# Gated cross-attention followed by a per-batch top-two mixture-of-experts feed-forward layer

A Trainium2 kernel in raw Bass, and a series of changes to it. Each change is traced through the code, then its result is given.

The five engines run separate instruction streams that are ordered only by counting semaphores. After attention over `NT` = 16 tiles, the feed-forward part loops over `B` = 2 batches, `TOP` = 2 expert slots, `NCH` = 2 chunks and `NF` feature blocks. The tensor engine puts first-layer sums into `ps` banks 4 to 7, the scalar engine applies Gelu, the vector engine splits the result into `h_hi` and `h_lo`, and `second_layer` accumulates into banks 0 to 3. The scalar engine then copies the batch's sums into `oT`, the tensor engine transposes them tile by tile into banks 4 to 7, and the vector engine adds them to `xt`. Several semaphores receive an initial credit (`FREE_BANKS`, `FREE_GELS`, `FREE_SPLITS`, `FREE_SUM`), so a wait that is to be met by completed work alone must add the same credit.

## The inputs

The reference program's inputs, by name, type and shape:

~~~text
x: float32 [2, 1024, 256]
ctx_1024: float32 [2, 64, 256]
g_xattn: float32 [1]
g_ffn: float32 [1]
L0_xattn_Wq: float32 [256, 1024]
L0_xattn_Wk: float32 [256, 1024]
L0_xattn_Wv: float32 [256, 1024]
L0_xattn_Wo: float32 [1024, 256]
L0_xattn_bo: float32 [256]
L0_ffn_gate_w: float32 [256, 8]
L0_ffn_w1: float32 [8, 256, 1024]
L0_ffn_b1: float32 [8, 1024]
L0_ffn_w2: float32 [8, 1024, 256]
L0_ffn_b2: float32 [8, 256]
~~~

## The kernel

This version passes the check below. Parts that the changes do not touch are left out, as marked.

~~~python
import concourse.bass as bass
from concourse import mybir
from contextlib import ExitStack
def gated_cross_attention_moe_kernel(nc, x, ctx_tokens, g_xattn, g_ffn, Wq, Wk, Wv, Wo, bo,
                                     gate_w, w1, b1, w2, b2, out):
    f32 = mybir.dt.float32
    f32r = mybir.dt.float32r
    u32 = mybir.dt.uint32
    ALU = mybir.AluOpType
    ACT = mybir.ActivationFunctionType
    AX = mybir.AxisListType.X
    ds = bass.ds
    P = 128
    B, S, D = x.shape
    M = ctx_tokens.shape[1]
    HD = Wq.shape[1]
    DH = 64
    H = HD // DH
    E, _, F = w1.shape
    TOP = 2
    NT = B * S // P
    TB = S // P
    KD = D // P
    NP = HD // P
    NF = F // P
    HM = H * M
    CH = 512
    NCH = S // CH
    BANK = 512
    NQ = B * TOP
    SCALE = DH ** -0.5
    EPS = 1e-5
    LEAD, LAG = 2, 3
    assert 2 * DH == P and 2 * M == P and B * M == P and TOP == 2 and NCH == 2 and KD == 2
    xf = x.rearrange("b s d -> (b s) d")
    cursor = [(nc.sbuf_base + 63) // 64 * 64]
    def place(name, shape, dtype=f32, at=None):
        size = 4
        for n in shape[1:]:
            size *= n
        offset = cursor[0] if at is None else at[0]
        t = nc.alloc_sbuf_tensor_at(name, shape, dtype, offset=offset)
        (cursor if at is None else at)[0] = offset + (size + 31) // 32 * 32
        return t
# ... lines 45 to 71 left out
    iota_row = place("iota_row", [1, E])
    b1sel = place("b1sel", [P, NF, NQ])
    b2sel = place("b2sel", [P, KD, B])
    swt = place("swt", [P, NQ])
# ... lines 76 to 87 left out
    stage_w1 = [place("stage_w1_0", [P, KD, F], at=first2)]
    stage_w2 = [place("stage_w2_0", [P, NF, D], at=first2)]
    w1_hi = [place("w1_hi_0", [P, KD, F], f32r, at=first2)]
    w1_lo = [place("w1_lo_0", [P, KD, F], f32r, at=first2)]
    w2_hi = [place("w2_hi_0", [P, NF, D], f32r, at=first2)]
    w2_lo = [place("w2_lo_0", [P, NF, D], f32r, at=first2)]
    oT = place("oT", [P, KD, S], at=first2)
    second = [max(first[0], first2[0])]
    second2 = [second[0]]
    a_hi = place("a_hi", [P, KD, B * HM], f32r, at=second)
    a_lo = place("a_lo", [P, KD, B * HM], f32r, at=second)
    vw = place("vw", [P, B * NP, 2 * D], f32r, at=second)
    sx = place("sx", [P, 2, HM], at=second)
    third = [second[0]]
    pT_hi = place("pT_hi", [P, 2, NP, P], f32r, at=second)
    pT_lo = place("pT_lo", [P, 2, NP, P], f32r, at=second)
    xT_hi = place("xT_hi", [P, 2, KD, P], f32r, at=second)
    xT_lo = place("xT_lo", [P, 2, KD, P], f32r, at=second)
    xn = place("xn", [P, 2, D], at=second)
    stage_w1.append(place("stage_w1_1", [P, KD, F], at=second2))
    stage_w2.append(place("stage_w2_1", [P, NF, D], at=second2))
    w1_hi.append(place("w1_hi_1", [P, KD, F], f32r, at=second2))
    w1_lo.append(place("w1_lo_1", [P, KD, F], f32r, at=second2))
    w2_hi.append(place("w2_hi_1", [P, NF, D], f32r, at=second2))
    w2_lo.append(place("w2_lo_1", [P, NF, D], f32r, at=second2))
    gel = place("gel", [P, 2, CH], at=second2)
    h_hi = place("h_hi", [P, 4, CH], f32r, at=second2)
    h_lo = place("h_lo", [P, 4, CH], f32r, at=third)
    b1_sb = place("b1_sb", [E, F], at=third)
    b2_sb = place("b2_sb", [E, D], at=third)
    assert second2[0] <= third[0] and third[0] <= second[0]
    def as_f32(ap):
        return ap.bitcast(f32)
    stack = ExitStack()
    with stack:
        ps = stack.enter_context(nc.psum_tensor("ps", [P, 8, BANK], f32))
        def sem(name):
            return stack.enter_context(nc.semaphore(name))
        ld_ctx, ld_wk, ld_wq, ld_wv, ld_wo = (sem("ld_" + n) for n in ("ctx", "wk", "wq", "wv", "wo"))
        ld_x = [sem(f"ld_x_{b}") for b in range(B)]
        ld_small, ld_b12 = sem("ld_small"), sem("ld_b12")
        ident_ready, zeros_ready, rows_ready = sem("ident_ready"), sem("zeros_ready"), sem("rows_ready")
        tanh_done, tgbo_ready = sem("tanh_done"), sem("tgbo_ready")
        grp_done, grp_act, grp_dve = sem("grp_done"), sem("grp_act"), sem("grp_dve")
        grp_hi = sem("grp_hi")
        stats_done, ve_ready, ln_done, rs_done, ln_step = (
            sem(n) for n in ("stats_done", "ve_ready", "ln_done", "rs_done", "ln_step"))
        ln_ready = sem("ln_ready")
        xn_ready, xb_ready, xT_done, xhi_ready, xlo_ready = (
            sem(n) for n in ("xn_ready", "xb_ready", "xT_done", "xhi_ready", "xlo_ready"))
        scores_done, max_done, sub_done, exp_done, sum_done, recip_done, mul_done = (
            sem(n) for n in ("scores_done", "max_done", "sub_done", "exp_done", "sum_done",
                             "recip_done", "mul_done"))
        pT_done, phi_ready, plo_ready, out_done, x1a_done, x1_done = (
            sem(n) for n in ("pT_done", "phi_ready", "plo_ready", "out_done", "x1a_done", "x1_done"))
        y_ready, yT_done, yhi_ready, ylo_ready = (
            sem(n) for n in ("y_ready", "yT_done", "yhi_ready", "ylo_ready"))
        rep_ready, logits_done, route_step, route_exp, hot_ready, hotT_done, hotT_ready, sel_done, sel_ready = (
            sem(n) for n in ("rep_ready", "logits_done", "route_step", "route_exp", "hot_ready",
                             "hotT_done", "hotT_ready", "sel_done", "sel_ready"))
        staged = [sem("staged_0"), sem("staged_1")]
        w_hi_done, w_lo_done = sem("w_hi_done"), sem("w_lo_done")
        h_done, gelu_done, hhi_ready, hlo_ready, w2_done = (
            sem(n) for n in ("h_done", "gelu_done", "hhi_ready", "hlo_ready", "w2_done"))
        FREE_BANKS, FREE_GELS, FREE_SPLITS = 4, 2, 4
        FREE_SUM = 1
        oT_ready, oTT_done, x2_done, stored = (
            sem(n) for n in ("oT_ready", "oTT_done", "x2_done", "stored"))
        groups = ([("ctxT", 0)] + [("kT", i) for i in range(2)] + [("wqT", i) for i in range(4)]
                  + [("A", i) for i in range(8)] + [("vT", i) for i in range(2)]
                  + [("VW", i) for i in range(8)])
        number = {g: n for n, g in enumerate(groups)}
        N_GRP = len(groups)
        reader = {}
        counts = {"act": 0, "dve": 0}
        for kind, i in groups:
            who = "act" if kind in ("kT", "wqT", "vT") and i % 2 == 0 else "dve"
            counts[who] += 1
            reader[(kind, i)] = (who, counts[who])
        def wait_group_read(eng, kind, i):
            who, n = reader[(kind, i)]
            eng.wait_ge(grp_act if who == "act" else grp_dve, n)
        STEPS = list(range(-LEAD, NT + LAG))
        LOOP0, LOOP1 = LAG + 1, NT - LEAD
        def run_steps(eng, step):
            for s in STEPS:
                if s < LOOP0:
                    step(s, s % 2)
            with eng.Fori(0, (LOOP1 - LOOP0) // 2) as i:
                step(LOOP0 + i * 2, 0)
                step(LOOP0 + 1 + i * 2, 1)
            for s in STEPS:
                if s >= LOOP1:
                    step(s, s % 2)
        def active(t):
            return not isinstance(t, int) or 0 <= t < NT
        def wait_pos(eng, s, v):
            if not isinstance(v, int) or v > 0:
                eng.wait_ge(s, v)
        block = stack.enter_context(nc.Block())
        @block.sync
        def _(sp):
            sp.dma_start(ctx_sb[:, :], ctx_tokens.rearrange("b m d -> (b m) d")).then_inc(ld_ctx, 16)
            sp.dma_start(wk_sb[:, :, :], Wk.rearrange("(k p) n -> p k n", p=P)).then_inc(ld_wk, 16)
            sp.dma_start(wq_sb[:, :, :], Wq.rearrange("(k p) n -> p k n", p=P)).then_inc(ld_wq, 16)
            sp.dma_start(wv_sb[:, :, :], Wv.rearrange("(k p) n -> p k n", p=P)).then_inc(ld_wv, 16)
            sp.dma_start(wo_sb[:, :, :], Wo.rearrange("(k p) n -> p k n", p=P)).then_inc(ld_wo, 16)
            sp.wait_ge(out_done, NT)
            sp.dma_start(b1_sb[:, :], b1).then_inc(ld_b12, 16)
            sp.dma_start(b2_sb[:, :], b2).then_inc(ld_b12, 16)
            sp.wait_ge(hot_ready, 1)
            for q in range(NQ):
                bq, slot = q // TOP, q % TOP
                e = sp.value_load(idx[0:1, bq * E + slot:bq * E + slot + 1], min_val=0, max_val=E - 1)
                if q >= TOP:
                    sp.wait_ge(w_lo_done, 2 + 2 * NCH * NF * (q - TOP))
                sp.dma_start(stage_w1[slot][:, :, :],
                             w1[ds(e, 1), :, :].rearrange("o (k p) n -> p (o k) n", p=P)).then_inc(staged[slot], 16)
                sp.dma_start(stage_w2[slot][:, :, :],
                             w2[ds(e, 1), :, :].rearrange("o (k p) n -> p (o k) n", p=P)).then_inc(staged[slot], 16)
            sp.wait_ge(w_lo_done, 2 + 2 * NCH * NF * TOP)
            sp.sem_inc(staged[0], 32)
            with sp.Fori(0, NT) as t:
                sp.wait_ge(x2_done, t + 1)
                sp.dma_start(out[ds(t * P, P), :],
                             xt[:, ds(t, 1), :].rearrange("p o d -> p (o d)")).then_inc(stored, 16)
            sp.wait_ge(stored, 16 * NT)
        @block.gpsimd
        def _(pool):
            nc.gpsimd.memset(ident[:, :], 0.0).then_inc(zeros_ready, 1)
            pool.wait_ge(zeros_ready, 1)
            nc.gpsimd.affine_select(out=ident[:, :], in_=ident[:, :], compare_op=ALU.not_equal, fill=1.0,
                                    base=0, pattern=[[-1, P]], channel_multiplier=1).then_inc(ident_ready, 1)
            nc.gpsimd.memset(kbd[:, :, :, :], 0.0).then_inc(zeros_ready, 1)
            nc.gpsimd.memset(vbd[:, :, :, :], 0.0).then_inc(zeros_ready, 1)
            nc.gpsimd.memset(ones_row[:, :], 1.0)
            for e in range(E):
                last = nc.gpsimd.memset(iota_row[:, e:e + 1], float(e))
            last.then_inc(rows_ready, 1)
            def step(s, par):
                t = s + LEAD
                if active(t):
                    if isinstance(t, int) and t == 0:
                        pool.wait_ge(tgbo_ready, 1)
                    pool.wait_ge(xn_ready, t + 1)
                    tile = xt[:, ds(t, 1), :].rearrange("p o d -> p (o d)")
                    nc.gpsimd.tensor_tensor(tile, tile, boB[:, :], ALU.add).then_inc(xb_ready, 1)
                t = s - 1
                if active(t):
                    q = (par - 1) % 2
                    pool.wait_ge(recip_done, t + 1)
                    pr = sx[:, q, :].rearrange("p (h m) -> p h m", m=M)
                    nc.gpsimd.tensor_tensor(pr, pr, rs[:, q, :].unsqueeze(2).broadcast_to([P, H, M]),
                                            ALU.mult).then_inc(mul_done, 1)
            run_steps(pool, step)
        @block.scalar
        def _(act):
            for b in range(B):
                act.dma_start(xt[:, b * TB:(b + 1) * TB, :],
                              xf[b * S:(b + 1) * S, :].rearrange("(t p) d -> p t d", p=P)).then_inc(ld_x[b], 16)
            act.dma_start(gg[:, 0:1], g_xattn.rearrange("(o n) -> o n", o=1).broadcast_to([P, 1])).then_inc(ld_small, 16)
            act.dma_start(gg[:, 1:2], g_ffn.rearrange("(o n) -> o n", o=1).broadcast_to([P, 1])).then_inc(ld_small, 16)
            act.dma_start(boB[:, :], bo.rearrange("(o n) -> o n", o=1).broadcast_to([P, D])).then_inc(ld_small, 16)
            act.dma_start(gate_sb[:, :, :], gate_w.rearrange("(k p) e -> p k e", p=P)).then_inc(ld_small, 16)
            act.wait_ge(ld_small, 64)
            nc.scalar.activation(tg[:, :], gg[:, :], ACT.Tanh).then_inc(tanh_done, 1)
            def rsqrt_guess(n):
                act.wait_ge(ve_ready, n)
                nc.scalar.activation(lnv[:, :], ve[:, :], ACT.Ln).then_inc(ln_done, 1)
                act.wait_ge(ln_done, n)
                nc.scalar.activation((rstd1 if n == 1 else rstd2)[:, :], lnv[:, :], ACT.Exp,
                                     scale=-0.5).then_inc(rs_done, 1)
            for kind, i in groups:
                n = number[(kind, i)]
                bank = ps[:, n % 8, :]
                if kind in ("kT", "vT") and i % 2 == 0:
                    act.wait_ge(grp_done, n + 1)
                    act.wait_ge(zeros_ready, 3)
                    dst = kbd if kind == "kT" else vbd
                    for h in range(2):
                        r = slice(h * DH, (h + 1) * DH)
                        last = nc.scalar.activation(
                            dst[r, 4 * i:4 * i + 4, :, h * M:(h + 1) * M],
                            bank[r, :].rearrange("p (m b j) -> p m b j", m=4, b=B), ACT.Copy,
                            scale=SCALE if kind == "kT" else 1.0)
                    last.then_inc(grp_act, 1)
                if kind == "wqT" and i % 2 == 0:
                    act.wait_ge(grp_done, n + 1)
                    nc.scalar.activation(wqT[:, 2 * i:2 * i + 2, :],
                                         bank.rearrange("p (m c) -> p m c", m=2), ACT.Copy).then_inc(grp_act, 1)
                if kind == "A":
                    act.wait_ge(grp_done, n + 1)
                    ct, mp = i // 4, i % 4
                    dst = a_hi[:, ct, :].rearrange("p (b m x) -> p m b x", b=B, x=P)[:, 2 * mp:2 * mp + 2, :, :]
                    nc.scalar.activation(dst, bank.rearrange("p (m b x) -> p m b x", m=2, b=B),
# ... lines 283 to 314 left out
                for par in range(2):
                    t = i * 2 + par
                    act.wait_ge(yT_done, t + 1)
                    for k in range(KD):
                        last = nc.scalar.activation(yT_hi[:, k, ds(t * P, P)], ps[:, 6 + par, k * P:(k + 1) * P],
                                                    ACT.Copy, accum_out=ysum[:, k, ds(t, 1)])
                    last.then_inc(yhi_ready, 1)
            act.wait_ge(route_step, 2)
            nc.scalar.activation(row[:, 2, :], row[:, 1, :], ACT.Exp).then_inc(route_exp, 1)
            act.wait_ge(staged[0], 32)
            act.wait_ge(sel_ready, 1)
            nc.scalar.activation(w1_hi[0][:, :, :], stage_w1[0][:, :, :], ACT.Copy).then_inc(w_hi_done, 1)
            nc.scalar.activation(w2_hi[0][:, :, :], stage_w2[0][:, :, :], ACT.Copy,
                                 scale=swt[:, 0:1]).then_inc(w_hi_done, 1)
            act.sem_inc(gelu_done, FREE_BANKS)
            with act.Fori(0, B) as b:
                for slot in range(TOP):
                    with act.Fori(0, NCH) as c:
                        for f in range(NF):
                            n = ((b * TOP + slot) * NCH + c) * NF + f
                            act.wait_ge(h_done, n + 1)
                            act.wait_ge(hlo_ready, n + 1)
                            nc.scalar.activation(gel[:, f % 2, :], ps[:, 4 + f % 4, :], ACT.Gelu,
                                                 bias=b1sel[:, f, ds(b * TOP + slot, 1)]).then_inc(gelu_done, 1)
                            nxt = 1 - slot
                            if f == 0:
                                act.wait_ge(w2_done, (b * TOP + slot) * NCH * NF + FREE_SPLITS)
                                act.wait_ge(staged[nxt], (b + 1 + slot) * 32)
                            nc.scalar.activation(w1_hi[nxt][:, ds(c, 1), f * P:(f + 1) * P],
                                                 stage_w1[nxt][:, ds(c, 1), f * P:(f + 1) * P],
                                                 ACT.Copy).then_inc(w_hi_done, 1)
                            sc = (b * TOP + slot + 1) if slot == 0 else b * 0 + (NQ // 2)
                            nc.scalar.activation(w2_hi[nxt][:, f, ds(c * P, P)],
                                                 stage_w2[nxt][:, f, ds(c * P, P)],
                                                 ACT.Copy, scale=swt[:, ds(sc, 1)]).then_inc(w_hi_done, 1)
                act.wait_ge(w2_done, (b + 1) * TOP * NCH * NF + FREE_SPLITS)
                act.wait_ge(oTT_done, b * TB + FREE_SUM)
                for c in range(NCH):
                    for d in range(KD):
                        nc.scalar.activation(oT[:, d, c * CH:(c + 1) * CH], ps[:, 2 * c + d, :], ACT.Identity,
                                             bias=b2sel[:, d, ds(b, 1)]).then_inc(oT_ready, 1)
        @block.vector
        def _(dve):
            def rstd_from(stats, mean, rstd, n):
                base = 7 * (n - 1)
                me, ce, mo, co = stats[:, :, 1], stats[:, :, 2], stats[:, :, 4], stats[:, :, 5]
                nc.vector.tensor_tensor(dm[:, :], me, mo, ALU.subtract).then_inc(ln_step, 1)
                nc.vector.tensor_tensor(mean[:, :], me, mo, ALU.add).then_inc(ln_step, 1)
                nc.vector.tensor_tensor(ve[:, :], ce, co, ALU.add).then_inc(ln_step, 1)
                dve.wait_ge(ln_step, base + 3)
                nc.vector.tensor_scalar(mean[:, :], mean[:, :], 0.5, None, ALU.mult)
                nc.vector.tensor_tensor(dm[:, :], dm[:, :], dm[:, :], ALU.mult)
                nc.vector.tensor_scalar(ve[:, :], ve[:, :], 1.0 / D, EPS, ALU.mult, ALU.add).then_inc(ln_step, 1)
                dve.wait_ge(ln_step, base + 4)
                nc.vector.scalar_tensor_tensor(ve[:, :], dm[:, :], 0.25, ve[:, :], ALU.mult, ALU.add).then_inc(ve_ready, 1)
                dve.wait_ge(ve_ready, n)
                dve.wait_ge(rs_done, n)
                nc.vector.scalar_tensor_tensor(nu[:, :], ve[:, :], -0.5, rstd[:, :], ALU.mult, ALU.mult).then_inc(ln_step, 1)
                dve.wait_ge(ln_step, base + 5)
                nc.vector.tensor_tensor(nu[:, :], nu[:, :], rstd[:, :], ALU.mult).then_inc(ln_step, 1)
                dve.wait_ge(ln_step, base + 6)
                nc.vector.scalar_tensor_tensor(rstd[:, :], nu[:, :], 1.5, rstd[:, :], ALU.add, ALU.mult).then_inc(ln_step, 1)
                dve.wait_ge(ln_step, base + 7)
            def x_stats(b):
                dve.wait_ge(ld_x[b], 16)
                with dve.Fori(b * TB, (b + 1) * TB) as t:
                    nc.vector.bn_stats(stats1[:, ds(t, 1), :].rearrange("p o s -> p (o s)"),
                                       xt[:, ds(t, 1), :].rearrange("p o d -> p (o d)")).then_inc(stats_done, 1)
            for kind, i in groups:
                n = number[(kind, i)]
                bank = ps[:, n % 8, :]
                if kind == "ctxT":
                    dve.wait_ge(grp_done, n + 1)
                    nc.vector.tensor_copy(ctxT[:, :, :], bank[:, 0:D].rearrange("p (k i) -> p k i", k=KD)).then_inc(grp_dve, 1)
                if kind in ("kT", "vT") and i % 2 == 1:
                    dve.wait_ge(grp_done, n + 1)
                    dve.wait_ge(zeros_ready, 3)
                    dst = kbd if kind == "kT" else vbd
                    for h in range(2):
                        r = slice(h * DH, (h + 1) * DH)
                        last = nc.vector.tensor_scalar(
                            dst[r, 4 * i:4 * i + 4, :, h * M:(h + 1) * M],
                            bank[r, :].rearrange("p (m b j) -> p m b j", m=4, b=B),
                            SCALE if kind == "kT" else 1.0, None, ALU.mult)
                    last.then_inc(grp_dve, 1)
                if kind == "wqT" and i % 2 == 1:
                    dve.wait_ge(grp_done, n + 1)
                    nc.vector.tensor_copy(wqT[:, 2 * i:2 * i + 2, :],
                                          bank.rearrange("p (m c) -> p m c", m=2)).then_inc(grp_dve, 1)
                if kind == "wqT" and i == 3:
                    for b in range(B):
                        x_stats(b)
                    dve.wait_ge(stats_done, NT)
                    rstd_from(stats1, mean1, rstd1, 1)
                if kind == "A":
                    ct, mp = i // 4, i % 4
                    view = [w[:, ct, :].rearrange("p (b m x) -> p m b x", b=B, x=P)[:, 2 * mp:2 * mp + 2, :, :]
                            for w in (a_hi, a_lo)]
                    dve.wait_ge(grp_hi, i + 1)
                    nc.vector.tensor_tensor(view[1], bank.rearrange("p (m b x) -> p m b x", m=2, b=B),
# ... lines 415 to 477 left out
            def y_tile(t, par):
                if not isinstance(t, int) or t >= 2:
                    dve.wait_ge(yT_done, t - 1)
                nc.vector.tensor_scalar(xn[:, par, :], xt[:, ds(t, 1), :].rearrange("p o d -> p (o d)"),
                                        mean2[:, ds(t, 1)], rstd2[:, ds(t, 1)], ALU.subtract,
                                        ALU.mult).then_inc(y_ready, 1)
            def y_low(t, par):
                dve.wait_ge(yhi_ready, t + 1)
                nc.vector.tensor_tensor(yT_lo[:, :, ds(t * P, P)],
                                        ps[:, 6 + par, 0:D].rearrange("p (k i) -> p k i", k=KD),
                                        as_f32(yT_hi[:, :, ds(t * P, P)]), ALU.subtract).then_inc(ylo_ready, 1)
# ... lines 489 to 501 left out
            def link(ins):
                done[0] += 1
                ins.then_inc(route_step, 1)
                dve.wait_ge(route_step, done[0])
            def by_batch(r):
                return row[:, r, :].rearrange("p (b e) -> p b e", b=B)
# ... lines 508 to 548 left out
            dve.wait_ge(sel_done, 1)
            nc.vector.tensor_copy(b1sel[:, :, :], ps[:, 2, 0:NF * NQ].rearrange("p (f q) -> p f q", q=NQ))
            nc.vector.tensor_copy(b2sel[:, :, :], ps[:, 3, 0:KD * B].rearrange("p (k b) -> p k b", b=B))
            nc.vector.tensor_copy(swt[:, :], ps[:, 3, 64:64 + NQ]).then_inc(sel_ready, 1)
            dve.wait_ge(sel_ready, 1)
            dve.wait_ge(w_hi_done, 1)
            nc.vector.tensor_tensor(w1_lo[0][:, :, :], stage_w1[0][:, :, :], as_f32(w1_hi[0][:, :, :]),
                                    ALU.subtract).then_inc(w_lo_done, 1)
            dve.wait_ge(w_hi_done, 2)
            nc.vector.scalar_tensor_tensor(w2_lo[0][:, :, :], stage_w2[0][:, :, :], swt[:, 0:1],
                                           as_f32(w2_hi[0][:, :, :]), ALU.mult, ALU.subtract).then_inc(w_lo_done, 1)
            dve.sem_inc(hlo_ready, FREE_GELS)
            with dve.Fori(0, B) as b:
                for slot in range(TOP):
                    with dve.Fori(0, NCH) as c:
                        for f in range(NF):
                            n = ((b * TOP + slot) * NCH + c) * NF + f
                            dve.wait_ge(gelu_done, n + 1 + FREE_BANKS)
                            dve.wait_ge(w2_done, n + 1)
                            nc.vector.tensor_copy(h_hi[:, f % 4, :], gel[:, f % 2, :]).then_inc(hhi_ready, 1)
                            dve.wait_ge(hhi_ready, n + 1)
                            nc.vector.tensor_tensor(h_lo[:, f % 4, :], gel[:, f % 2, :], as_f32(h_hi[:, f % 4, :]),
                                                    ALU.subtract).then_inc(hlo_ready, 1)
                            nxt = 1 - slot
                            dve.wait_ge(w_hi_done, n * 2 + 3)
                            nc.vector.tensor_tensor(w1_lo[nxt][:, ds(c, 1), f * P:(f + 1) * P],
                                                    stage_w1[nxt][:, ds(c, 1), f * P:(f + 1) * P],
                                                    as_f32(w1_hi[nxt][:, ds(c, 1), f * P:(f + 1) * P]),
                                                    ALU.subtract).then_inc(w_lo_done, 1)
                            dve.wait_ge(w_hi_done, n * 2 + 4)
                            sc = (b * TOP + slot + 1) if slot == 0 else b * 0 + (NQ // 2)
                            nc.vector.scalar_tensor_tensor(w2_lo[nxt][:, f, ds(c * P, P)],
                                                           stage_w2[nxt][:, f, ds(c * P, P)], swt[:, ds(sc, 1)],
                                                           as_f32(w2_hi[nxt][:, f, ds(c * P, P)]), ALU.mult,
                                                           ALU.subtract).then_inc(w_lo_done, 1)
                for tt in range(TB):
                    t = b * TB + tt
                    tile = xt[:, ds(t, 1), :].rearrange("p o d -> p (o d)")
                    dve.wait_ge(oTT_done, t + 1 + FREE_SUM)
                    nc.vector.tensor_tensor(tile, ps[:, 4 + tt % 4, 0:D], tile, ALU.add).then_inc(x2_done, 1)
        @block.tensor
        def _(pe):
            mm = nc.tensor.matmul
            pe.wait_ge(ident_ready, 1)
            def three(acc, hi_w, lo_w, hi_x, lo_x, start, stop):
                mm(acc, hi_w, hi_x, start=start, stop=False)
                mm(acc, hi_w, lo_x, start=False, stop=False)
                return mm(acc, lo_w, hi_x, start=False, stop=stop)
            for kind, i in groups:
                n = number[(kind, i)]
                bank = ps[:, n % 8, :]
                if n >= 8:
                    wait_group_read(pe, *groups[n - 8])
                if kind == "ctxT":
                    pe.wait_ge(ld_ctx, 16)
                    for k in range(KD):
                        last = nc.tensor.transpose(bank[:, k * P:(k + 1) * P], ctx_sb[:, k * P:(k + 1) * P], ident[:, :])
                if kind in ("kT", "vT"):
                    w_sb = wk_sb if kind == "kT" else wv_sb
                    pe.wait_ge(ld_wk if kind == "kT" else ld_wv, 16)
                    wait_group_read(pe, "ctxT", 0)
                    for m in range(4):
                        for k in range(KD):
                            c0 = (4 * i + m) * P
                            last = mm(bank[:, m * P:(m + 1) * P], w_sb[:, k, c0:c0 + P], ctxT[:, k, :],
                                      start=(k == 0), stop=(k == KD - 1))
                if kind == "wqT":
                    pe.wait_ge(ld_wq, 16)
                    for m in range(2):
                        for k in range(KD):
                            c0 = (2 * i + m) * P
                            last = nc.tensor.transpose(bank[:, (m * KD + k) * P:(m * KD + k + 1) * P],
                                                       wq_sb[:, k, c0:c0 + P], ident[:, :])
                if kind == "A":
# ... lines 623 to 637 left out
            def step(s, par):
# ... lines 639 to 657 left out
                if active(t):
                    pe.wait_ge(xlo_ready, t + 1)
                    wait_pos(pe, sub_done, t - 1)
                    boff = (t // TB) * HM
                    for c in range(2):
                        for k in range(KD):
# ... lines 664 to 668 left out
                if active(t):
                    wait_pos(pe, x1_done, t)
                    bm = (t // TB) * NP
                    for m in range(NP):
                        if m % 4 == 0:
# ... lines 674 to 682 left out
            pe.wait_ge(xlo_ready, NT)
            def y_transpose(t, par):
                pe.wait_ge(y_ready, t + 1)
                if not isinstance(t, int) or t >= 2:
                    pe.wait_ge(ylo_ready, t - 1)
                for k in range(KD):
                    last = nc.tensor.transpose(ps[:, 6 + par, k * P:(k + 1) * P], xn[:, par, k * P:(k + 1) * P],
                                               ident[:, :])
                last.then_inc(yT_done, 1)
            y_transpose(0, 0)
            y_transpose(1, 1)
            with pe.Fori(1, NT // 2) as i:
                y_transpose(i * 2, 0)
                y_transpose(i * 2 + 1, 1)
            pe.wait_ge(rep_ready, 1)
            pe.wait_ge(sub_done, NT)
            for b in range(B):
                for k in range(KD):
                    last = mm(ps[0:1, 0, b * E:(b + 1) * E], rep[:, k, b:b + 1], gate_sb[:, k, :],
                              start=(k == 0), stop=(k == KD - 1))
            last.then_inc(logits_done, 1)
            pe.wait_ge(hot_ready, 1)
            for r in range(NQ + B):
                last = mm(ps[0:E, 1, r:r + 1], hot[:, r, :], ones_row[0:1, 0:1], start=True, stop=True)
            last.then_inc(hotT_done, 1)
            pe.wait_ge(hotT_ready, 1)
            pe.wait_ge(ld_b12, 32)
            for f in range(NF):
                mm(ps[:, 2, f * NQ:(f + 1) * NQ], b1_sb[:, f * P:(f + 1) * P], hotT[:, 0:NQ], start=True, stop=True)
            for k in range(KD):
                mm(ps[:, 3, k * B:(k + 1) * B], b2_sb[:, k * P:(k + 1) * P], hotT[:, NQ:NQ + B], start=True, stop=True)
            mm(ps[:, 3, 64:64 + NQ], ones_row[:, :], row[:, 13, 0:NQ], start=True, stop=True).then_inc(sel_done, 1)
            pe.wait_ge(sel_ready, 1)
            pe.wait_ge(ylo_ready, NT)
            pe.sem_inc(w2_done, FREE_SPLITS)
            pe.sem_inc(oTT_done, FREE_SUM)
            def first_layer(slot, c, f, b):
                n = ((b * TOP + slot) * NCH + c) * NF + f
                tok = (b * NCH + c) * CH
                pe.wait_ge(gelu_done, n + 1)
                for k in range(KD):
                    hi, lo = (w[slot][:, k, f * P:(f + 1) * P] for w in (w1_hi, w1_lo))
                    last = three(ps[:, 4 + f % 4, :], hi, lo, yT_hi[:, k, ds(tok, CH)], yT_lo[:, k, ds(tok, CH)],
                                 k == 0, k == KD - 1)
                last.then_inc(h_done, 1)
            def second_layer(slot, c, f, b):
                n = ((b * TOP + slot) * NCH + c) * NF + f
                pe.wait_ge(hlo_ready, n + 1 + FREE_GELS)
                for d in range(KD):
                    hi, lo = (w[slot][:, f, d * P:(d + 1) * P] for w in (w2_hi, w2_lo))
                    acc = ps[:, ds(c * KD + d, 1), :].rearrange("p o n -> p (o n)")
                    last = three(acc, hi, lo, h_hi[:, f % 4, :], h_lo[:, f % 4, :],
                                 slot == 0 and f == 0, slot == TOP - 1 and f == NF - 1)
                last.then_inc(w2_done, 1)
            with pe.Fori(0, B) as b:
                for slot in range(TOP):
                    with pe.Fori(0, NCH) as c:
                        pe.wait_ge(w_lo_done, (b * TOP + slot) * (2 * NCH * NF) + 2)
                        for f in range(NF):
                            first_layer(slot, c, f, b)
                            if f >= 2:
                                second_layer(slot, c, f - 2, b)
                        second_layer(slot, c, NF - 2, b)
                        second_layer(slot, c, NF - 1, b)
                for tt in range(TB):
                    pe.wait_ge(oT_ready, b * NCH * KD + (2 if tt < TB // 2 else 4))
                    if tt >= 4:
                        pe.wait_ge(x2_done, b * TB + tt - 3)
                    for d in range(KD):
                        last = nc.tensor.transpose(ps[:, 4 + tt % 4, d * P:(d + 1) * P],
                                                   oT[:, d, tt * P:(tt + 1) * P], ident[:, :])
                    last.then_inc(oTT_done, 1)
                pe.wait_ge(x2_done, (b + 1) * TB)
_INS = ["x", "ctx_1024", "g_xattn", "g_ffn", "L0_xattn_Wq", "L0_xattn_Wk", "L0_xattn_Wv", "L0_xattn_Wo",
        "L0_xattn_bo", "L0_ffn_gate_w", "L0_ffn_w1", "L0_ffn_b1", "L0_ffn_w2", "L0_ffn_b2"]
def kernel(**inputs):
    import numpy as _np
    import concourse.bacc as _bacc
    from concourse import mybir as _mybir
    from concourse.bass_utils import run_bass_kernel_spmd as _run
    nc = _bacc.Bacc("TRN2", target_bir_lowering=False, num_devices=1)
    arrays, args = {}, []
    for name in _INS:
        a = _np.ascontiguousarray(inputs[name])
        arrays[f"in_{name}_dram"] = a
        args.append(nc.dram_tensor(f"in_{name}_dram", a.shape, _mybir.dt.from_np(a.dtype), kind="ExternalInput").ap())
    shape = inputs["x"].shape
    out = nc.dram_tensor("out_0_dram", (shape[0] * shape[1], shape[2]), _mybir.dt.float32,
                         kind="ExternalOutput").ap()
    gated_cross_attention_moe_kernel(nc, *args, out)
    r = _run(nc, [arrays], core_ids=[0])
    return r.results[0]["out_0_dram"].reshape(shape)
~~~

## The check

Each version is built for the chip and then run in the instruction-level simulator with its race detector on. The run must end, and the outputs must be finite and agree with the reference within bounds. A version can fail by a data race (a PSUM bank conflict among them), a semaphore race, a deadlock, NaN or inf, wrong values, a read of memory that it has not written, or a refusal by the build. The simulator fills memory that was never written with NaN and refuses most reads of bytes that still belong to an earlier tile.

## Change 1, to the kernel above

~~~diff
--- before.py
+++ after.py
@@ -348,7 +348,7 @@
                                                  stage_w2[nxt][:, f, ds(c * P, P)],
                                                  ACT.Copy, scale=swt[:, ds(sc, 1)]).then_inc(w_hi_done, 1)
                 act.wait_ge(w2_done, (b + 1) * TOP * NCH * NF + FREE_SPLITS)
-                act.wait_ge(oTT_done, b * TB + FREE_SUM)
+                act.wait_ge(oTT_done, b * TB)
                 for c in range(NCH):
                     for d in range(KD):
                         nc.scalar.activation(oT[:, d, c * CH:(c + 1) * CH], ps[:, 2 * c + d, :], ACT.Identity,
@@ -584,7 +584,7 @@
                 for tt in range(TB):
                     t = b * TB + tt
                     tile = xt[:, ds(t, 1), :].rearrange("p o d -> p (o d)")
-                    dve.wait_ge(oTT_done, t + 1 + FREE_SUM)
+                    dve.wait_ge(oTT_done, t + 1)
                     nc.vector.tensor_tensor(tile, ps[:, 4 + tt % 4, 0:D], tile, ALU.add).then_inc(x2_done, 1)
         @block.tensor
         def _(pe):
~~~

The scalar and vector engines now wait on `oTT_done` without adding `FREE_SUM`, while the tensor engine's `pe.sem_inc(oTT_done, FREE_SUM)` stays. Two things are to be checked: whether the scalar engine writes `oT` only after the previous batch's transposes have read it, and whether `oTT_done` at `t + 1` implies that tile `t`'s transposes have filled `ps[:, 4 + tt % 4, 0:D]`.

`pe.sem_inc(oTT_done, FREE_SUM)` puts the count at 1 before the expert loop, and each tile's last transpose adds 1, so tile `t` is complete only at `t + 2`. For `b = 1` the scalar engine waits for 8, which is reached after tile 6. The `w2_done` wait in front of it needs every `second_layer` of batch 1, and the tensor engine issues those after tile 7's transposes. The TensorE page of the Trainium skill states that matmuls start and complete in program order, so `oT` has been read before it is overwritten.

The vector engine's add for tile 0 waits for `oTT_done` at 1, and the initial increment alone meets that. Once it has done batch 0's last weight split, it reads `ps[:, 4 + tt % 4, 0:D]`, bank 4. The tensor engine transposes tile 0 into bank 4 only after `oT_ready` reaches 2, and its `x2_done` wait starts at `tt >= 4`. Nothing orders that write against the read, so the add can take leftover first-layer sums and the two accesses can collide.

Verdict: it fails with a data race.

Result: the version failed with a data race.

~~~text
PsumBankConflict: PSUM bank conflict (core 0): PE WRITE(ps) and the earlier DVE READ(ps) both use PSUM bank 4, partitions 0-31, and nothing orders them: the earlier instruction is DVE instruction #428 and engine PE is only synchronized with DVE instructions through #425. Two engines may not access one 2048-byte PSUM bank within the same 32-partition quadrant at the same time, reads included and whether or not their bytes overlap (here partitions 0-127 on DVE and 0-127 on PE): the bank is one single-ported RAM per partition and the hardware does not arbitrate. On trn2 the NEFF runs to completion and NRT reports TRAINIUM_NC_ERROR_TYPE_PSUM_COLLISION (NRT_EXEC_COMPLETED_WITH_ERR, code 1004), a colliding read can return corrupted data and a colliding Activation or DVE write is mostly dropped; measured for every pairing of a PE write, an Activation read or write and a DVE read or write in one block, clean across quadrants and across banks. Order the two with a semaphore wait, or put them on different banks. (neuron-cc's scheduler fences such pairs, in a pass concourse does not run; Tile serializes the accesses to each PSUM bank.)
[cut]
~~~

## Change 2, to the kernel above

~~~diff
--- before.py
+++ after.py
@@ -348,7 +348,7 @@
                                                  stage_w2[nxt][:, f, ds(c * P, P)],
                                                  ACT.Copy, scale=swt[:, ds(sc, 1)]).then_inc(w_hi_done, 1)
                 act.wait_ge(w2_done, (b + 1) * TOP * NCH * NF + FREE_SPLITS)
-                act.wait_ge(oTT_done, b * TB + FREE_SUM)
+                act.wait_ge(oTT_done, b * TB)
                 for c in range(NCH):
                     for d in range(KD):
                         nc.scalar.activation(oT[:, d, c * CH:(c + 1) * CH], ps[:, 2 * c + d, :], ACT.Identity,
@@ -584,7 +584,7 @@
                 for tt in range(TB):
                     t = b * TB + tt
                     tile = xt[:, ds(t, 1), :].rearrange("p o d -> p (o d)")
-                    dve.wait_ge(oTT_done, t + 1 + FREE_SUM)
+                    dve.wait_ge(oTT_done, t + 1)
                     nc.vector.tensor_tensor(tile, ps[:, 4 + tt % 4, 0:D], tile, ALU.add).then_inc(x2_done, 1)
         @block.tensor
         def _(pe):
@@ -715,7 +715,6 @@
             pe.wait_ge(sel_ready, 1)
             pe.wait_ge(ylo_ready, NT)
             pe.sem_inc(w2_done, FREE_SPLITS)
-            pe.sem_inc(oTT_done, FREE_SUM)
             def first_layer(slot, c, f, b):
                 n = ((b * TOP + slot) * NCH + c) * NF + f
                 tok = (b * NCH + c) * CH
~~~

The change removes the tensor engine's initial `pe.sem_inc(oTT_done, FREE_SUM)` and takes `FREE_SUM` out of the scalar and vector engines' waits on `oTT_done`. Two things are to be checked: whether the vector engine's wait for `t + 1` implies that tile `t`'s transposes are complete, and whether the scalar engine's wait for `b * TB` keeps `oT` intact until its earlier readers finish.

`oTT_done` now starts at 0, and its only printed increment is `last.then_inc(oTT_done, 1)`, attached to the `d = KD - 1` transpose of each tile. Matmuls complete in program order on the tensor engine, so both transposes of tile `t` and all earlier ones are done when the count is `t + 1`. The vector engine's wait for `t + 1` therefore finds bank `4 + tt % 4` filled. The bank is reused four tiles later, and there `pe.wait_ge(x2_done, b * TB + tt - 3)` requires the add of tile `tt - 4`.

For `b = 0` the scalar engine waits for 0, and no transpose has read `oT` yet. For `b = 1` it waits for 8, which is all `TB` = 8 tiles of batch 0, so every reader of `oT` has finished.

No circle arises. The scalar engine's target of `b * TB` is made entirely by the previous batch, its activations raise `oT_ready`, the transposes follow, and then the adds raise `x2_done`. `FREE_SUM` stays defined but no printed line uses it.

Verdict: it passes the check.

Result: the version passed the check.

## Change 3, on top of change 2

~~~diff
--- before.py
+++ after.py
@@ -124,8 +124,7 @@
         def sem(name):
             return stack.enter_context(nc.semaphore(name))
         ld_ctx, ld_wk, ld_wq, ld_wv, ld_wo = (sem("ld_" + n) for n in ("ctx", "wk", "wq", "wv", "wo"))
-        ld_x = [sem(f"ld_x_{b}") for b in range(B)]
-        ld_small, ld_b12 = sem("ld_small"), sem("ld_b12")
+        ld_x, ld_small, ld_b12 = sem("ld_x"), sem("ld_small"), sem("ld_b12")
         ident_ready, zeros_ready, rows_ready = sem("ident_ready"), sem("zeros_ready"), sem("rows_ready")
         tanh_done, tgbo_ready = sem("tanh_done"), sem("tgbo_ready")
         grp_done, grp_act, grp_dve = sem("grp_done"), sem("grp_act"), sem("grp_dve")
@@ -150,7 +149,6 @@
         h_done, gelu_done, hhi_ready, hlo_ready, w2_done = (
             sem(n) for n in ("h_done", "gelu_done", "hhi_ready", "hlo_ready", "w2_done"))
         FREE_BANKS, FREE_GELS, FREE_SPLITS = 4, 2, 4
-        FREE_SUM = 1
         oT_ready, oTT_done, x2_done, stored = (
             sem(n) for n in ("oT_ready", "oTT_done", "x2_done", "stored"))
         groups = ([("ctxT", 0)] + [("kT", i) for i in range(2)] + [("wqT", i) for i in range(4)]
@@ -244,7 +242,7 @@
         def _(act):
             for b in range(B):
                 act.dma_start(xt[:, b * TB:(b + 1) * TB, :],
-                              xf[b * S:(b + 1) * S, :].rearrange("(t p) d -> p t d", p=P)).then_inc(ld_x[b], 16)
+                              xf[b * S:(b + 1) * S, :].rearrange("(t p) d -> p t d", p=P)).then_inc(ld_x, 16)
             act.dma_start(gg[:, 0:1], g_xattn.rearrange("(o n) -> o n", o=1).broadcast_to([P, 1])).then_inc(ld_small, 16)
             act.dma_start(gg[:, 1:2], g_ffn.rearrange("(o n) -> o n", o=1).broadcast_to([P, 1])).then_inc(ld_small, 16)
             act.dma_start(boB[:, :], bo.rearrange("(o n) -> o n", o=1).broadcast_to([P, D])).then_inc(ld_small, 16)
@@ -376,7 +374,7 @@
                 nc.vector.scalar_tensor_tensor(rstd[:, :], nu[:, :], 1.5, rstd[:, :], ALU.add, ALU.mult).then_inc(ln_step, 1)
                 dve.wait_ge(ln_step, base + 7)
             def x_stats(b):
-                dve.wait_ge(ld_x[b], 16)
+                dve.wait_ge(ld_x, 16 * (b + 1))
                 with dve.Fori(b * TB, (b + 1) * TB) as t:
                     nc.vector.bn_stats(stats1[:, ds(t, 1), :].rearrange("p o s -> p (o s)"),
                                        xt[:, ds(t, 1), :].rearrange("p o d -> p (o d)")).then_inc(stats_done, 1)
~~~

The per-batch semaphores `ld_x[b]` become one `ld_x`, on which `x_stats` waits for `16 * (b + 1)`, and the constant `FREE_SUM` is deleted. Two things are to be checked: whether `ld_x` at `16 * (b + 1)` implies that all of batch `b` has landed in `xt` before `bn_stats` reads it, and whether no remaining code needs `FREE_SUM`.

The scalar queue issues two loads into `xt`, one for each of `B` = 2 batches, back to back with no wait between them. Both now add 16 to `ld_x`. `x_stats(0)` waits for 16 and `x_stats(1)` for 32. The DMA page of the Trainium skill explains that the 16 is made of single increments from up to 16 engines that finish independently, and that two transfers in flight on one semaphore can fill each other's count.

Both transfers span 128 partitions and use 16 engines. If eight engines have finished their shares of both transfers, `ld_x` stands at 16 while the other eight still owe shares of batch 0. `dve.wait_ge(ld_x, 16 * (b + 1))` with `b = 0` then passes, and `bn_stats` reads partitions of `xt` that have not landed. The wait for 32 needs both loads in full and is sound, but it comes second.

For `FREE_SUM`, the version it starts from has already dropped its three printed uses, so deleting the constant affects no printed line. The first `ld_x` wait is ambiguous about which transfer met it.

Verdict: it fails with a semaphore race.

Result: the version failed with a semaphore race.

~~~text
SemaphoreRace: DVE (I-1109) waits for semaphore $105 ld_x >= 16, which can be met by Activation (I-301) (incremented it to 16) and also by Activation (I-302) (incremented it to 32): on hardware the wait may pass after either.
~~~

## Change 4, to the kernel above

~~~diff
--- before.py
+++ after.py
@@ -348,7 +348,7 @@
                                                  stage_w2[nxt][:, f, ds(c * P, P)],
                                                  ACT.Copy, scale=swt[:, ds(sc, 1)]).then_inc(w_hi_done, 1)
                 act.wait_ge(w2_done, (b + 1) * TOP * NCH * NF + FREE_SPLITS)
-                act.wait_ge(oTT_done, b * TB + FREE_SUM)
+                act.wait_ge(oTT_done, b * TB)
                 for c in range(NCH):
                     for d in range(KD):
                         nc.scalar.activation(oT[:, d, c * CH:(c + 1) * CH], ps[:, 2 * c + d, :], ACT.Identity,
~~~

The scalar engine's wait on `oTT_done` before it writes `oT` drops `FREE_SUM`, while the tensor engine's initial increment and the vector engine's wait keep it. Two things are to be checked: whether the previous batch's last transpose has read `oT` before the new activations overwrite it, and whether the preceding `w2_done` wait is met only after that batch's transposes and the current batch's sums.

`oTT_done` starts at `FREE_SUM` = 1 and gains 1 per transposed tile, so for `b = 1` the scalar engine's wait for 8 is met after tile 6 and does not itself cover tile 7. The tensor engine closes batch 0 with `pe.wait_ge(x2_done, (b + 1) * TB)`, which needs 8 adds. The add of tile 7 waits for `t + 1 + FREE_SUM` = 9, so tile 7's transposes have read `oT` before any matmul of batch 1 is issued.

`w2_done` starts at `FREE_SPLITS` = 4 and gains 1 per `second_layer`, `TOP * NCH * NF` per batch. The scalar engine's target `(b + 1) * TOP * NCH * NF + FREE_SPLITS` is reached only when every second layer up to batch `b` has finished. For `b = 1` those lie behind the `x2_done` wait, so passing it implies tile 7's transposes, and banks 0 to 3 hold complete sums.

For `b = 0` the wait is for 0. No transpose has read `oT`, and the increment that met the former 1 precedes the expert loop, hence every `second_layer` that `w2_done` counts.

Verdict: it passes the check.

Result: the version passed the check.

## Change 5, to the kernel above

~~~diff
--- before.py
+++ after.py
@@ -727,7 +727,7 @@
                 last.then_inc(h_done, 1)
             def second_layer(slot, c, f, b):
                 n = ((b * TOP + slot) * NCH + c) * NF + f
-                pe.wait_ge(hlo_ready, n + 1 + FREE_GELS)
+                pe.wait_ge(hlo_ready, n + 1)
                 for d in range(KD):
                     hi, lo = (w[slot][:, f, d * P:(d + 1) * P] for w in (w2_hi, w2_lo))
                     acc = ps[:, ds(c * KD + d, 1), :].rearrange("p o n -> p (o n)")
@@ -735,9 +735,10 @@
                                  slot == 0 and f == 0, slot == TOP - 1 and f == NF - 1)
                 last.then_inc(w2_done, 1)
             with pe.Fori(0, B) as b:
+                pe.wait_ge(oT_ready, b * NCH * KD)
                 for slot in range(TOP):
+                    pe.wait_ge(w_lo_done, (b * TOP + slot) * (2 * NCH * NF) + 2)
                     with pe.Fori(0, NCH) as c:
-                        pe.wait_ge(w_lo_done, (b * TOP + slot) * (2 * NCH * NF) + 2)
                         for f in range(NF):
                             first_layer(slot, c, f, b)
                             if f >= 2:
~~~

The change drops `FREE_GELS` from `second_layer`'s wait on `hlo_ready`, moves the `w_lo_done` wait outside the `NCH` loop and adds an `oT_ready` wait per batch. Two things are to be checked: whether both chunks find their slot's weight splits complete after one `w_lo_done` wait, and whether `hlo_ready` at `n + 1` implies that `h_hi` and `h_lo` hold split `n`.

The vector engine raises `w_lo_done` by 2 before its loop and by 2 per trip, and each slot has `NCH * NF` trips, which prepare the other slot's weights. The target `(b * TOP + slot) * (2 * NCH * NF) + 2` does not contain `c`. It covers all trips of the earlier slots, so one wait suffices for both chunks, and during the slot only `nxt = 1 - slot` is written. The added `oT_ready` wait asks for 0, then for 4, which the tiles with `tt >= TB // 2` have already waited for.

`dve.sem_inc(hlo_ready, FREE_GELS)` starts `hlo_ready` at 2, so split `n` is finished only at `n + 3`. `second_layer` for `n = 0` waits for 1, which the credit meets. `gelu_done` starts at 4, so `first_layer` 0, 1 and 2 pass their waits for 1, 2 and 3 without any Gelu. The tensor engine then reads `h_hi[:, 0, :]` with no dependence on split 0.

The vector engine writes that slot after Gelu 0, and its `w2_done` wait for 1 is met by the initial 4. It is ordered after `first_layer` 0 only, so this write of `h_hi` and `second_layer` 0's read are unordered.

Verdict: it fails with a data race.

Result: the version failed with a data race.

~~~text
RaceCondition: Single-core race (core 0)
WRITE(h_hi_113) without proper synchronization with prior op READ(h_hi_113) which is PE instruction #767, but this WRITE is only synchronized with PE instructions through #749.
Prior Instruction I-3282 :  PE Matmult out=[dt.float32@ps_set:R[PE_tmp_3278][[4096, 128], [1, 512]]] in=[dt.float32r@h_hi_113_set:[[2048, 128], [1, 512]], dt.float32r@w2_lo_0_95_set+128:[[2048, 128], [1, 128]]] start_tensor_calc=False stop_tensor_calc=False tile_size=(128, 128) tile_position=(0, 0)  update:S[w2_done]++1
Current Instruction I-1654 : DVE TensorCopy wait:S[w2_done]>=R[DVE_tmp_1651] out=[dt.float32r@h_hi_113_set:[[2048, 128], [1, 512]]] in=[dt.float32@gel_112_set:[[1024, 128], [1, 512]]]  update:S[hhi_ready]++1
~~~
